# A change to a kernel

A Trainium2 kernel in raw Bass for eight cores. Each change is traced through the code before it is run; then its result is given, and at the end why.

## The inputs

From the reference program:

~~~python
kernel_name = 'mk_sandwich_d1_jaxref_2048_734a41'
def setup_inputs(seed: int = 0):
    np.random.seed(seed)
    _w = jnp.asarray
    def _L0_attn_setup():
        import jax, jax.numpy as jnp
        import numpy as np
        B, S, D, H = (2, 2048, 2048, 16)
        HD = D // H
        key = jax.random.key(seed)
        ks = jax.random.split(key, 5)
        scale = 0.02
        return {'hidden_states': jax.random.normal(ks[0], (B, S, D), dtype=jnp.float32), 'Wqkv_w': jax.random.normal(ks[1], (3 * D, D), dtype=jnp.float32) * scale, 'Wqkv_b': jax.random.normal(ks[2], (3 * D,), dtype=jnp.float32) * scale, 'out_w': jax.random.normal(ks[3], (D, D), dtype=jnp.float32) * scale, 'out_b': jax.random.normal(ks[4], (D,), dtype=jnp.float32) * scale}
    _L0_attn_in = _L0_attn_setup()
    def _L0_ffn_setup():
        import jax, jax.numpy as jnp
        import numpy as np
        LHS_BITS = 8
        RHS_BITS = 8
        def fake_quant(x, bits, axes):
            qmax = 2.0 ** (bits - 1) - 1.0
            amax = jnp.max(jnp.abs(x), axis=axes, keepdims=True)
            scale = jnp.where(amax > 0, amax / qmax, jnp.ones_like(amax))
            q = jnp.clip(jnp.round(x / scale), -qmax, qmax) * scale
            return x + jax.lax.stop_gradient(q - x)
        key = jax.random.key(seed)
        k1, k2, k3 = jax.random.split(key, 3)
        B, S, D, F = (4, 2048, 2048, 2048)
        x = jax.random.normal(k1, (B, S, D), dtype=jnp.float32)
        kernel = jax.random.normal(k2, (D, F), dtype=jnp.float32) * (1.0 / np.sqrt(D))
        bias = jax.random.normal(k3, (F,), dtype=jnp.float32) * 0.02
        return {'x': x, 'kernel': kernel, 'bias': bias}
    _L0_ffn_in = _L0_ffn_setup()
    _d = {
        "L0_attn_hidden_states": _L0_attn_in["hidden_states"],
        "L0_attn_Wqkv_w": _L0_attn_in["Wqkv_w"],
        "L0_attn_Wqkv_b": _L0_attn_in["Wqkv_b"],
        "L0_attn_out_w": _L0_attn_in["out_w"],
        "L0_attn_out_b": _L0_attn_in["out_b"],
        "L0_ffn_kernel": _L0_ffn_in["kernel"],
        "L0_ffn_bias": _L0_ffn_in["bias"],
    }
    _x0 = _d["L0_attn_hidden_states"]
    _d["L0_attn_hidden_states"] = jax.random.normal(jax.random.fold_in(jax.random.key(seed), 1), (4, 4096, 2048), dtype=_x0.dtype)
    del _x0
    return _d
~~~

## The kernel

This version passes the check below. Parts that the changes do not touch are left out, as marked.

~~~python
import numpy as np
from contextlib import ExitStack
import concourse.bass as bass
import concourse.mybir as mybir
from concourse.bass_utils import run_bass_kernel_spmd
F32 = mybir.dt.float32
BF16 = mybir.dt.bfloat16
I32 = mybir.dt.int32
AF = mybir.ActivationFunctionType
OP = mybir.AluOpType
AX = mybir.AxisListType.X
B, S, D, H, HD = 4, 4096, 2048, 16, 128
TA, TO = 4096, 2048
# ... lines 14 to 23 stand in the diff
DEN_G = 4
NT = 64
HEADROOM = 60.0
ROUND = 12582912.0
def build_program():
    nc = bass.Bass("TRN2", target_bir_lowering=False)
    x_in = nc.dram_tensor("x", [TA, D], F32, kind="ExternalInput").ap()
    wqk = nc.dram_tensor("wqk", [128, 32 * 2048], F32, kind="ExternalInput").ap()
    wv_d = nc.dram_tensor("wv", [128, 4 * 8192], F32, kind="ExternalInput").ap()
    wo_d = nc.dram_tensor("wo", [128, 16 * 2048], F32, kind="ExternalInput").ap()
    kern_d = nc.dram_tensor("kern", [128, 16 * 2048], F32, kind="ExternalInput").ap()
    kernT_d = nc.dram_tensor("kernT", [128, 16 * 2048], F32, kind="ExternalInput").ap()
    bqkv_d = nc.dram_tensor("bqkv", [128, 48], F32, kind="ExternalInput").ap()
    bvrow_d = nc.dram_tensor("bvrow", [1, 2048], F32, kind="ExternalInput").ap()
    obrow_d = nc.dram_tensor("obrow", [1, 2048], F32, kind="ExternalInput").ap()
    fbrow_d = nc.dram_tensor("fbrow", [1, 2048], F32, kind="ExternalInput").ap()
    out_d = nc.dram_tensor("out", [TO, D], F32, kind="ExternalOutput").ap()
    khh = nc.dram_tensor("khh", [H, 128, TA], BF16, kind="Internal").ap()
    vhh = nc.dram_tensor("vhh", [32, 128, 2048], BF16, kind="Internal").ap()
    qhh = nc.dram_tensor("qhh", [H, 128, TO], BF16, kind="Internal").ap()
    ctxh = nc.dram_tensor("ctxh", [H, 128, TO], BF16, kind="Internal").ap()
# ... lines 45 to 51 stand in the diff
    E = ctx.enter_context
    def sem(name):
        return E(nc.semaphore(name))
# ... lines 55 to 72 stand in the diff
    sk_ld = sem("sk_ld")
    k_ld, v_ld, q_ld = pair("k_ld"), pair("v_ld"), pair("q_ld")
    kern_ld, kern_q = sem("kern_ld"), sem("kern_q")
    s_mm, p_exp, pv_mm, ctx_ev = sem("s_mm"), sem("p_exp"), sem("pv_mm"), sem("ctx_ev")
    acc_ok, den_ok, den_mm, den_ev = sem("acc_ok"), sem("den_ok"), sem("den_mm"), sem("den_ev")
    ctx_st = [sem("ctx_st%d" % i) for i in range(4)]
    wo_ld = [sem("wo_ld%d" % i) for i in range(4)]
    ob_ld, bq_ld, ct_ld = sem("ob_ld"), sem("bq_ld"), pair("ct_ld")
    xr_ld = [sem("xr_ld%d" % i) for i in range(4)]
    out_mm, ffn_mm, xqt_mm, xqt_ev = sem("out_mm"), sem("ffn_mm"), sem("xqt_mm"), sem("xqt_ev")
    var_ok, rstd_ok, nm_ok, t_ok = sem("var_ok"), sem("rstd_ok"), sem("nm_ok"), sem("t_ok")
    m3_ok, c_ok, inv_ok, cs_ok, q_ok = sem("m3_ok"), sem("c_ok"), sem("inv_ok"), sem("cs_ok"), sem("q_ok")
    z_ev, zs_ok, zr_ok, ab_ok, u_ok = sem("z_ev"), sem("zs_ok"), sem("zr_ok"), sem("ab_ok"), sem("u_ok")
    out_ok, out_st = sem("out_ok"), pair("out_st")
    ones_f = E(nc.sbuf_tensor("ones_f", [1, 128], F32))
    ones_rbf = E(nc.sbuf_tensor("ones_rbf", [1, 128], BF16))
    epsv = E(nc.sbuf_tensor("epsv", [128, 1], F32))
    bqkv = E(nc.sbuf_tensor("bqkv_sb", [128, 48], F32))
    smal = E(nc.sbuf_tensor("smal", [128, 16], F32))
    sm1 = E(nc.sbuf_tensor("sm1", [1, 16], F32))
    skT = E(nc.sbuf_tensor("skT", [128, 16], F32))
    skpT = E(nc.sbuf_tensor("skpT", [128, 16], F32))
# ... lines 95 to 130 stand in the diff
    psO = [ps3.enter_context(nc.psum_tensor("psO0", [128, 512], F32)),
# ... lines 132 to 147 stand in the diff
    ctxt0 = st3a.enter_context(nc.sbuf_tensor("ctxt0", [128, 2048], BF16))
    st3 = ExitStack()
    A3 = st3.enter_context
    Kh = [A3(nc.sbuf_tensor("Kh0", [128, 4096], BF16))]
    Vh = [A3(nc.sbuf_tensor("Vh0", [128, 4096], BF16))]
    Qh = [A3(nc.sbuf_tensor("Qh0", [128, 2048], BF16))]
# ... lines 154 to 157 left out
    Kh.append(A3(nc.sbuf_tensor("Kh1", [128, 4096], BF16)))
    Vh.append(A3(nc.sbuf_tensor("Vh1", [128, 4096], BF16)))
    Qh.append(A3(nc.sbuf_tensor("Qh1", [128, 2048], BF16)))
    negc.append(A3(nc.sbuf_tensor("negc1", [128, 2048], BF16)))
    P = [A3(nc.sbuf_tensor("P%d" % i, [128, 3072 if i < 5 else 1536], BF16)) for i in range(6)]
# ... lines 163 to 168 left out
    st3.close()
    st4 = ExitStack()
    A4 = st4.enter_context
    wob = [A4(nc.sbuf_tensor("wob%d" % i, [128, 8192], BF16)) for i in range(3)] + [wob3]
    ctxt = [ctxt0, A4(nc.sbuf_tensor("ctxt1", [128, 2048], BF16))]
    xt = [A4(nc.sbuf_tensor("xt%d" % i, [128, 2048], BF16)) for i in range(4)]
    xc = A4(nc.sbuf_tensor("xc", [128, 2048], F32))
    xq = A4(nc.sbuf_tensor("xq", [128, 2048], BF16))
    xqT = A4(nc.sbuf_tensor("xqT", [128, 2048], BF16))
# ... lines 178 to 197 left out
    st4.close()
    st3a.close()
    def sync_program(e):
        def load_ctx(i):
            e.dma_start(ctxt[i % 2][:].rearrange("p (h t) -> p h t", h=H),
                        ctxh[:, :, i * 128:(i + 1) * 128].transpose([1, 0, 2])).then_inc(ct_ld[i % 2], 16)
# ... lines 204 to 249 stand in the diff
            p = h % 2
            if h >= 2:
                e.wait_ge(pv_mm, 4 * NG * (h - 1))
            e.dma_start(Kh[p][:], khh[h][:, :]).then_inc(k_ld[p], 16)
            e.dma_start(Vh[p][:], vhh[:, :, h * 128:(h + 1) * 128].transpose([1, 0, 2])).then_inc(v_ld[p], 16)
            e.dma_start(Qh[p][:], qhh[h][:, :]).then_inc(q_ld[p], 16)
            e.dma_start(negc[p][0:96:32, :], nch[h:h + 1, :].broadcast_to([3, TO])).then_inc(q_ld[p], 16)
        load_head(0)
        e.dma_start(SKb[:], sksh.rearrange("(o f) -> o f", o=1).broadcast_to([128, 2048])).then_inc(sk_ld, 16)
        e.dma_start(RSKb[:], skrh.rearrange("(o f) -> o f", o=1).broadcast_to([128, 2048])).then_inc(sk_ld, 16)
        for t in range(NT):
# ... lines 261 to 265 left out
            if qt == 0 and h + 1 < H:
# ... lines 267 to 273 left out
        e.dma_start(bqB[:], bqh.broadcast_to([128, 2048])).then_inc(bq_ld, 16)
# ... lines 275 to 282 left out
        for i in range(12, 16):
            store_out(i)
        e.wait_ge(out_st[0], 128)
        e.wait_ge(out_st[1], 128)
    def gpsimd_program(e):
        e.memset(ident[:], 1.0)
# ... lines 289 to 304 stand in the diff
        def load_wo(fg):
            e.dma_start(wob[fg][:].rearrange("p (dc f) -> p dc f", dc=16),
                        wo_v[:, :, fg * 512:(fg + 1) * 512]).then_inc(wo_ld[fg], 16)
        load_wo(3)
        e.wait_ge(pv_mm, 4 * NG * 15)
# ... lines 310 to 312 left out
        load_wo(2)
        e.wait_ge(stage_end, 8)
        e.dma_start(obr[0:128:32, :], obrow_d.rearrange("o (r f) -> (o r) f", r=4)).then_inc(ob_ld, 16)
        for i in range(16):
            if i >= 4:
# ... lines 318 to 376 stand in the diff
            t, g = n // NG, n % NG
            h = t // 4
            if g == 0:
                if t >= 2:
                    e.wait_ge(ctx_ev, t - 1)
                if t % 4 == 0:
                    e.wait_ge(v_ld[h % 2], 16 * (h // 2 + 1))
            for j in range(G_CHUNKS[g]):
                kc = G_FIRST[g] + j
                col = j * 512 + (G_CHUNKS[g - 1] * 512 if g % 2 else 0)
                mm = e.matmul(psO[t % 2][:], Vh[h % 2][:, kc * 128:(kc + 1) * 128], P[g // 2][:, col:col + 512],
                              start=(kc == 0), stop=(kc == 31), skip_group_check=True)
            mm.then_inc(pv_mm, 1)
        n = 0
        for t in range(NT):
# ... lines 392 to 396 left out
            for g in range(NG):
                if n >= 2:
                    e.wait_ge(p_exp, n - 1)
                if t >= 1 and g == DEN_G:
                    e.wait_ge(den_ok, t)
                    e.matmul(psS[n % 2][:, 1024:1536], onesm[:], accb[:], start=True, stop=True).then_inc(den_mm, 1)
                if t >= 1 and g == DEN_G + 2:
                    e.wait_ge(den_ev, t)
                for j in range(G_CHUNKS[g]):
                    r = 32 * j
                    e.matmul(psS[n % 2][:, j * 512:(j + 1) * 512], onesm[r:r + 1, :],
                             negc[p][r:r + 1, qt * 512:(qt + 1) * 512], start=True, stop=False)
                for j in range(G_CHUNKS[g]):
                    kc = G_FIRST[g] + j
                    mm = e.matmul(psS[n % 2][:, j * 512:(j + 1) * 512], Kh[p][:, kc * 128:(kc + 1) * 128],
                                  Qh[p][:, qt * 512:(qt + 1) * 512], start=False, stop=True)
                mm.then_inc(s_mm, 1)
# ... lines 414 to 420 left out
        e.matmul(psS[0][:, 1024:1536], onesm[:], accb[:], start=True, stop=True).then_inc(den_mm, 1)
# ... lines 422 to 424 left out
        for i in range(18):
            if i < 16:
# ... lines 427 to 429 left out
                for fg in range(4):
                    r = 32 * fg
                    e.matmul(psY[:, fg * 512:(fg + 1) * 512], onesm[r:r + 1, :], obr[r:r + 1, :],
                             start=True, stop=False, tile_position=(r, 0))
                for fg in range(4):
                    e.wait_ge(wo_ld[fg], 16)
                    for dc in range(DC):
                        mm = e.matmul(psY[:, fg * 512:(fg + 1) * 512], ctxt[i % 2][:, dc * 128:(dc + 1) * 128],
                                      wob[fg][:, dc * 512:(dc + 1) * 512], start=False, stop=(dc == DC - 1))
                    mm.then_inc(out_mm, 1)
            if i >= 2:
                j = i - 2
                e.wait_ge(xqt_ev, 2 * (j + 1))
                for fg in range(4):
                    if j >= 1:
                        e.wait_ge(z_ev, 4 * (j - 1) + fg + 1)
                    for dc in range(DC):
                        mm = e.matmul(psF[:, fg * 512:(fg + 1) * 512], xqT[:, dc * 128:(dc + 1) * 128],
                                      kq[:, dc * 2048 + fg * 512:dc * 2048 + (fg + 1) * 512],
                                      start=(dc == 0), stop=(dc == DC - 1))
                    mm.then_inc(ffn_mm, 1)
            if 1 <= i <= 16:
# ... lines 452 to 454 left out
                for dc in range(DC):
                    tr = e.transpose(psQ[:, dc * 128:(dc + 1) * 128], xq[:, dc * 128:(dc + 1) * 128], ident[:])
                    if dc % 8 == 7:
                        tr.then_inc(xqt_mm, 1)
    def vector_program(v):
        v.memset(ones_f[:], 1.0)
        v.memset(ones_rbf[:], 1.0)
        v.memset(epsv[:], 1e-5)
# ... lines 463 to 472 stand in the diff
        v.reciprocal(skrT[:], skT[:])
# ... lines 474 to 577 stand in the diff
        def quant_kernel(h, step):
            if step == 0:
                v.wait_ge(kern_ld, 16 * (h + 1))
                v.tensor_mul(kst[:], kst[:], RSKb[:])
                v.drain()
            elif step == 1:
                v.tensor_scalar(kst[:], kst[:], ROUND, ROUND, OP.add, OP.subtract)
# ... lines 585 to 587 left out
        def normalise_context(t, slot):
# ... lines 589 to 593 left out
            v.reciprocal(rden[:], rden[:])
# ... lines 595 to 630 left out
        def stats(into, of, c):
            return v.bn_stats(into[:, c * 6:(c + 1) * 6], of[:, c * 512:(c + 1) * 512])
        def project_stats(i, c):
            if i < 16:
                v.wait_ge(out_mm, 4 * i + c + 1)
                stats(bnO, psY, c)
        def relu_scale(j):
            v.drain()
            v.reduce_max(zmax[:, 4:5], zmax[:, 0:4], axis=AX)
            v.drain()
            v.tensor_scalar(zmax[:, 5:6], zmax[:, 4:5], 1.0 / 127.0, 1e-30, OP.mult, OP.max)
            v.drain()
            v.reciprocal(zmax[:, 6:7], zmax[:, 5:6]).then_inc(zs_ok, 1)
        def input_scale(j):
# ... lines 645 to 649 left out
            v.reciprocal(amax[:, 1:2], amax[:, 0:1]).then_inc(inv_ok, 1)
            v.tensor_mul(sx[j % 2][:], amax[:, 0:1], r3[:, 1:2])
        def round_input(j):
# ... lines 653 to 655 left out
            v.tensor_scalar(xq[:], xc[:], ROUND, ROUND, OP.add, OP.subtract).then_inc(q_ok, 1)
# ... lines 657 to 662 left out
        def variances(i):
            v.drain()
            if i < 16:
                v.bn_aggr(mvO[:], bnO[:])
            if i >= 3:
                v.bn_aggr(mvZ[:], bnZ[:])
# ... lines 669 to 671 left out
            if i >= 3:
                v.tensor_scalar(var2[:, 1:2], mvZ[:, 1:2], zmax[:, 5:6], zmax[:, 5:6], OP.mult, OP.mult)
            v.drain().then_inc(var_ok, 1)
        def evict_ffn(j, c):
            if 0 <= j < 16:
# ... lines 677 to 680 left out
                v.scalar_tensor_tensor(z, psF[:, c * 512:(c + 1) * 512], sx[j % 2][:, 0:1],
                                       bqB[:, c * 512:(c + 1) * 512], OP.mult, OP.add).then_inc(z_ev, 1)
                v.drain()
                v.reduce_max(zmax[:, c:c + 1], z, axis=AX)
        for i in range(19):
# ... lines 686 to 703 left out
            if i < 16:
                v.scalar_tensor_tensor(nm[:], mvO[:, 0:1], -1.0, rstd2[:, 0:1], OP.mult, OP.mult).then_inc(nm_ok, 1)
            if j >= 0:
                v.tensor_mul(za[:], zmax[:, 5:6], rstd2[:, 1:2])
                v.drain()
                v.scalar_tensor_tensor(zb[:], mvZ[:, 0:1], -1.0, za[:], OP.mult, OP.mult).then_inc(ab_ok, 1)
            evict_ffn(i - 2, 1)
            if i < 16:
# ... lines 712 to 718 left out
                v.bn_aggr(mvX[:], bnX[:])
                v.drain()
                v.tensor_scalar_mul(m3[:], mvX[:, 0:1], -1.0).then_inc(m3_ok, 1)
            evict_ffn(i - 2, 2)
            if j >= 0:
                v.wait_ge(u_ok, j + 1)
# ... lines 725 to 770 stand in the diff
        for t in range(NT):
            h, qt = t // 4, t % 4
            for g in range(NG):
                s.wait_ge(s_mm, n + 1)
                if t >= 1 and g in (0, 4, 6, 8, 10):
# ... lines 776 to 778 left out
                s.activation(P[g // 2][:, col:col + w], psS[n % 2][:, 0:w], AF.Exp,
                             scale=SMS).then_inc(p_exp, 1)
# ... lines 781 to 784 left out
        for i in range(19):
            j = i - 3
            if 2 <= i <= 17:
                for k in range(2):
                    s.wait_ge(xqt_mm, 2 * (i - 2) + k + 1)
                    s.activation(xqT_v[:, k, :], psQ[:, k * 1024:(k + 1) * 1024], AF.Copy).then_inc(xqt_ev, 1)
            if j >= 0:
                s.wait_ge(zs_ok, j + 1)
                s.activation(zt[j % 2][:], zt[j % 2][:], AF.Relu, scale=zmax[:, 6:7]).then_inc(zr_ok, 1)
            if 1 <= i <= 16:
                s.wait_ge(inv_ok, i)
                s.activation(xc[:], xc[:], AF.Identity, scale=amax[:, 1:2]).then_inc(cs_ok, 1)
            if i < 16 or j >= 0:
                s.wait_ge(var_ok, i + 1)
                s.activation(rstd2[:], var2[:], AF.Ln, bias=epsv[:, 0:1])
                s.drain()
                s.activation(rstd2[:], rstd2[:], AF.Exp, scale=-0.5).then_inc(rstd_ok, 1)
            if i < 16:
                s.wait_ge(nm_ok, i + 1)
                s.activation(xc[:], psY[:], AF.Identity, bias=nm[:, 0:1], scale=rstd2[:, 0:1]).then_inc(t_ok, 1)
            if j >= 0:
                s.wait_ge(ab_ok, j + 1)
                s.activation(zt[j % 2][:], zq[:], AF.Identity, bias=zb[:, 0:1], scale=za[:, 0:1]).then_inc(u_ok, 1)
            if i < 16:
                s.wait_ge(m3_ok, i + 1)
                s.activation(xc[:], xt[i % 4][:], AF.Identity, bias=m3[:, 0:1])
                s.activation(r3[:, 0:1], mvX[:, 1:2], AF.Ln, bias=epsv[:, 0:1])
                s.drain()
                s.activation(r3[:, 1:2], r3[:, 0:1], AF.Exp, scale=-0.5).then_inc(c_ok, 1)
# ... lines 814 to 829 left out
    ctx.close()
    return nc
def _arrange(inputs):
# ... lines 833 to 851 left out
    bqkv = np.ascontiguousarray(bq[:6144].reshape(48, 128).T)
# ... lines 853 to 859 left out
def kernel(L0_attn_hidden_states, L0_attn_Wqkv_w, L0_attn_Wqkv_b,
# ... lines 861 to 868 left out
    for c in range(NCORE):
        seq, half = c // 2, c % 2
# ... lines 871 to 878 left out
    for c in range(NCORE):
        seq, half = c // 2, c % 2
        out[seq, half * 2048:(half + 1) * 2048, :] = res.results[c]["out"]
    return out
~~~

## The check

Each version is built for the chip and then run in the instruction-level simulator with its race detector on. The run must end, and the outputs must be finite and agree with the reference within bounds. A version can fail by a data race, a semaphore race, a deadlock, NaN or inf, wrong values, a read of memory that it has not written, or a refusal by the build. The simulator fills memory that was never written with NaN and refuses most reads of bytes that still belong to an earlier tile.

## Change 1, to the kernel above

~~~diff
--- before.py
+++ after.py
@@ -14,10 +14,15 @@
 DC = 16
 SMS = 0.08838834764831845
 NCORE = 8
-def n_tt(fc):
-    return 4 if fc < 16 else 8
-def tt_before(fc):
-    return 4 * fc if fc <= 16 else 64 + 8 * (fc - 16)
+def v_group(t, vg):
+    if vg >= 2:
+        return 256 + 32 * (vg - 2) + t
+    if t >= 16:
+        return 224 + 16 * vg + t - 16
+    return 4 * vg + t if t < 4 else 2 * t + vg
+def v_count(n):
+    return n if n < 32 else n - 192
+Q0, K0 = 32, 96
 G_CHUNKS = [3, 3, 3, 3, 2, 3, 3, 3, 3, 3, 3]
 G_FIRST = [sum(G_CHUNKS[:g]) for g in range(11)]
 NG = 11
@@ -45,7 +50,7 @@
     sksh = nc.dram_tensor("sksh", [2048], F32, kind="Internal").ap()
     skrh = nc.dram_tensor("skrh", [2048], F32, kind="Internal").ap()
     nqh = nc.dram_tensor("nqh", [H, TO], BF16, kind="Internal").ap()
-    mkh = nc.dram_tensor("mkh", [H, 1], F32, kind="Internal").ap()
+    mkh = nc.dram_tensor("mkh", [4, 32], F32, kind="Internal").ap()
     nch = nc.dram_tensor("nch", [H, TO], BF16, kind="Internal").ap()
     bqh = nc.dram_tensor("bqh", [1, 2048], BF16, kind="Internal").ap()
     ctx = ExitStack()
@@ -55,18 +60,20 @@
     def pair(name):
         return [sem(name + "0"), sem(name + "1")]
     stage_end = sem("stage_end")
-    bias_ld = sem("bias_ld")
-    kt_ld, kt_max = pair("kt_ld"), pair("kt_max")
+    bias_ld, fb_ld = sem("bias_ld"), sem("fb_ld")
+    kt_ld, kt_max = pair("kt_ld"), sem("kt_max")
     skale_ok, skale_st = sem("skale_ok"), sem("skale_st")
     const_ok, fbias_ok, fbias_st = sem("const_ok"), sem("fbias_ok"), sem("fbias_st")
     x_ld = pair("x_ld")
-    ln1_v, ln1_s = sem("ln1_v"), sem("ln1_s")
-    ident_ok, ln1_end = sem("ident_ok"), sem("ln1_end")
+    ln1_v, ln1_s, ident_ok = sem("ln1_v"), sem("ln1_s"), sem("ident_ok")
     h1t_mm, h1t_ev = sem("h1t_mm"), sem("h1t_ev")
-    w_ld, wv_ld = pair("w_ld"), pair("wv_ld")
+    w_ld = pair("w_ld")
+    wv0_ld = [sem("wv0_ld%d" % i) for i in range(4)]
+    wv_ld = [None, sem("wv1_ld"), sem("wv2_ld"), sem("wv3_ld")]
     bv_ld = sem("bv_ld")
     proj_mm, proj_ev = sem("proj_mm"), sem("proj_ev")
-    q_st, k_st, v_st = pair("q_st"), pair("k_st"), pair("v_st")
+    qk_st = [sem("qk_st%d" % i) for i in range(4)]
+    v_st = pair("v_st")
     sq_ok, nrm_mm, nrm_ev = sem("sq_ok"), sem("nrm_mm"), sem("nrm_ev")
     nq_st, kmax_ok, mk_st, bnd_ld = pair("nq_st"), sem("kmax_ok"), sem("mk_st"), sem("bnd_ld")
     bnd_v, bnd_s, shift_ok, shift_st = sem("bnd_v"), sem("bnd_s"), sem("shift_ok"), sem("shift_st")
@@ -95,36 +102,33 @@
     skrT = E(nc.sbuf_tensor("skrT", [128, 16], F32))
     onesm = E(nc.sbuf_tensor("onesm", [128, 128], BF16))
     ident = E(nc.sbuf_tensor("ident", [128, 128], BF16))
-    st12 = ExitStack()
-    wfc = [st12.enter_context(nc.sbuf_tensor("wfc0", [128, 2048], BF16)),
-           st12.enter_context(nc.sbuf_tensor("wfc1", [128, 2048], BF16))]
-    h1fm = st12.enter_context(nc.sbuf_tensor("h1fm", [128, 16 * 4096], BF16))
     st1 = ExitStack()
     A1 = st1.enter_context
-    xst = [A1(nc.sbuf_tensor("xst0", [128, 2048], F32)), A1(nc.sbuf_tensor("xst1", [128, 2048], F32))]
-    h1t = [A1(nc.sbuf_tensor("h1t0", [128, 2048], BF16)), A1(nc.sbuf_tensor("h1t1", [128, 2048], BF16))]
+    h1fm = A1(nc.sbuf_tensor("h1fm", [128, 16 * 4096], BF16))
+    wvb = [A1(nc.sbuf_tensor("wvb0", [128, 8192], BF16)), A1(nc.sbuf_tensor("wvb1", [128, 8192], BF16))]
+    wfc = [A1(nc.sbuf_tensor("wfc0", [128, 2048], BF16)), A1(nc.sbuf_tensor("wfc1", [128, 2048], BF16))]
+    bvB = A1(nc.sbuf_tensor("bvB", [128, 2048], BF16))
+    qk = [A1(nc.sbuf_tensor("qk%d" % i, [128, 512], BF16)) for i in range(4)]
+    sq = [A1(nc.sbuf_tensor("sq%d" % i, [128, 512], BF16)) for i in range(4)]
+    vst = [A1(nc.sbuf_tensor("vst0", [128, 512], BF16)), A1(nc.sbuf_tensor("vst1", [128, 512], BF16))]
+    nqrow = [A1(nc.sbuf_tensor("nqrow0", [128, 512], BF16)), A1(nc.sbuf_tensor("nqrow1", [128, 512], BF16))]
+    nk2 = A1(nc.sbuf_tensor("nk2", [128, 32], F32))
+    bn1 = A1(nc.sbuf_tensor("bn1", [128, 24], F32))
+    mv1 = [A1(nc.sbuf_tensor("mv10", [128, 2], F32)), A1(nc.sbuf_tensor("mv11", [128, 2], F32))]
+    nm1 = [A1(nc.sbuf_tensor("nm10", [128, 1], F32)), A1(nc.sbuf_tensor("nm11", [128, 1], F32))]
+    rs1 = [A1(nc.sbuf_tensor("rs10", [128, 2], F32)), A1(nc.sbuf_tensor("rs11", [128, 2], F32))]
+    st1x = ExitStack()
+    xst = [st1x.enter_context(nc.sbuf_tensor("xst0", [128, 2048], F32)),
+           st1x.enter_context(nc.sbuf_tensor("xst1", [128, 2048], F32))]
+    h1t = st1x.enter_context(nc.sbuf_tensor("h1t", [128, 2048], BF16))
+    st1x.close()
     ktst = [A1(nc.sbuf_tensor("ktst0", [128, 2048], F32)), A1(nc.sbuf_tensor("ktst1", [128, 2048], F32))]
-    sqtr = A1(nc.sbuf_tensor("sqtr", [128, 2048], BF16))
-    bqu = A1(nc.sbuf_tensor("bqu", [1, 2048], I32))
-    bq_bf = A1(nc.sbuf_tensor("bq_bf", [1, 2048], BF16))
+    fb_row, bq_row = ktst[0][0:1, :], ktst[1][0:1, 0:1024].bitcast(BF16)
+    kmax = A1(nc.sbuf_tensor("kmax", [128, 9], F32))
+    bndq = A1(nc.sbuf_tensor("bndq", [128, 256], BF16))
+    bnd = A1(nc.sbuf_tensor("bnd", [128, 256], F32))
+    shift = A1(nc.sbuf_tensor("shift", [128, 256], BF16))
     st1.close()
-    st2 = ExitStack()
-    A2 = st2.enter_context
-    wvb = A2(nc.sbuf_tensor("wvb0", [128, 8192], BF16))
-    bvB = A2(nc.sbuf_tensor("bvB", [128, 2048], BF16))
-    kout = [A2(nc.sbuf_tensor("kout0", [128, 4096], BF16)), A2(nc.sbuf_tensor("kout1", [128, 4096], BF16))]
-    qout = [A2(nc.sbuf_tensor("qout0", [128, 2048], BF16)), A2(nc.sbuf_tensor("qout1", [128, 2048], BF16))]
-    vst = [A2(nc.sbuf_tensor("vst0", [128, 512], BF16)), A2(nc.sbuf_tensor("vst1", [128, 512], BF16))]
-    sqbuf = A2(nc.sbuf_tensor("sqbuf", [128, 4096], BF16))
-    nqrow = [A2(nc.sbuf_tensor("nqrow0", [1, 1024], BF16)), A2(nc.sbuf_tensor("nqrow1", [1, 1024], BF16))]
-    bv_bf = A2(nc.sbuf_tensor("bv_bf", [1, 2048], BF16))
-    nk2 = A2(nc.sbuf_tensor("nk2", [128, 128], F32))
-    kmax = A2(nc.sbuf_tensor("kmax", [128, 1], F32))
-    bndq = A2(nc.sbuf_tensor("bndq", [128, 256], BF16))
-    bnd = A2(nc.sbuf_tensor("bnd", [128, 256], F32))
-    shift = A2(nc.sbuf_tensor("shift", [128, 256], BF16))
-    st2.close()
-    st12.close()
     ps3 = ExitStack()
     psS = [ps3.enter_context(nc.psum_tensor("psS0", [128, 1536], F32)),
            ps3.enter_context(nc.psum_tensor("psS1", [128, 1536], F32))]
@@ -132,16 +136,16 @@
            ps3.enter_context(nc.psum_tensor("psO1", [128, 512], F32))]
     ps3.close()
     ps1 = ExitStack()
-    psT = [ps1.enter_context(nc.psum_tensor("psT0", [128, 2048], BF16)),
-           ps1.enter_context(nc.psum_tensor("psT1", [128, 2048], BF16))]
+    psT = ps1.enter_context(nc.psum_tensor("psT", [128, 2048], BF16))
+    psN = [ps1.enter_context(nc.psum_tensor("psN0", [128, 512], F32)),
+           ps1.enter_context(nc.psum_tensor("psN1", [128, 512], F32))]
     ps1.close()
     psY = E(nc.psum_tensor("psY", [128, 2048], F32))
     ps4 = ExitStack()
     psQ = ps4.enter_context(nc.psum_tensor("psQ", [128, 2048], BF16))
     ps4.close()
     psF = E(nc.psum_tensor("psF", [128, 2048], F32))
-    psB = [psF[:, 0:512], psF[:, 512:1024]]
-    quart = [(psY, 0), (psY, 512), (psY, 1024), (psY, 1536)]
+    psB = [psF[:, k * 512:(k + 1) * 512] for k in range(4)]
     st3a = ExitStack()
     kq = st3a.enter_context(nc.sbuf_tensor("kq", [128, 16 * 2048], BF16))
     wob3 = st3a.enter_context(nc.sbuf_tensor("wob3", [128, 8192], BF16))
@@ -204,46 +208,95 @@
         def store_out(j):
             e.wait_ge(out_ok, j + 1)
             e.dma_start(out_d[j * 128:(j + 1) * 128, :], zt[j % 2][:]).then_inc(out_st[j % 2], 16)
+        def load_x(i):
+            if i >= 2:
+                e.wait_ge(ln1_s, i - 1)
+            e.dma_start(xst[i % 2][:], x_in[i * 128:(i + 1) * 128, :]).then_inc(x_ld[i % 2], 16)
+        def store_v(t, vg):
+            m = v_count(v_group(t, vg))
+            e.wait_ge(proj_ev, v_group(t, vg) + 1)
+            e.dma_start(vhh[t][:, vg * 512:(vg + 1) * 512], vst[m % 2][:]).then_inc(v_st[m % 2], 16)
+        def store_norms(head):
+            e.wait_ge(nrm_ev, head + 1)
+            e.dma_start(nqh[head:head + 1, :].rearrange("o (r f) -> (o r) f", r=4),
+                        nqrow[head % 2][0:128:32, :]).then_inc(nq_st[head % 2], 16)
+        load_x(0)
+        load_x(1)
         e.dma_start(bqkv[:], bqkv_d[:]).then_inc(bias_ld, 16)
-        for j in range(16):
-            if j >= 2:
-                e.wait_ge(kt_max[j % 2], j // 2)
-            e.dma_start(ktst[j % 2][:], kernT_d[:, j * 2048:(j + 1) * 2048]).then_inc(kt_ld[j % 2], 16)
-        e.wait_ge(kt_max[0], 8)
-        e.wait_ge(kt_max[1], 8)
-        e.dma_start(ktst[0][0:1, :], fbrow_d[:]).then_inc(bias_ld, 16)
-        e.wait_ge(fbias_ok, 1)
-        e.dma_start(bqh[:], bq_bf[:]).then_inc(fbias_st, 16)
-        e.wait_ge(fbias_st, 16)
-        for i in range(32):
-            if i < 2:
-                e.wait_ge(fbias_ok, 1)
-            else:
-                e.wait_ge(ln1_v, 2 * (i - 1))
-            e.dma_start(xst[i % 2][:], x_in[i * 128:(i + 1) * 128, :]).then_inc(x_ld[i % 2], 16)
-        for k in range(2 * H):
-            e.wait_ge(nrm_ev, 2 * (k + 1))
-            e.dma_start(nqh[k // 2:k // 2 + 1, (k % 2) * 1024:(k % 2) * 1024 + 1024],
-                        nqrow[k % 2][:]).then_inc(nq_st[k % 2], 16)
+        for k in range(4):
+            e.wait_ge(wv0_ld[k], 16)
+        load_x(2)
+        load_x(3)
+        e.wait_ge(wv_ld[1], 16)
+        load_x(4)
+        for t in range(4):
+            store_v(t, 0)
+        load_x(5)
+        for t in range(4):
+            store_v(t, 1)
+        for t in range(4, 16):
+            if t + 2 < 16:
+                load_x(t + 2)
+            store_v(t, 0)
+            store_v(t, 1)
+        load_x(16)
+        load_x(17)
+        for fc in range(16):
+            for tt in range(4):
+                n = Q0 + 4 * fc + tt
+                e.wait_ge(proj_ev, n + 1)
+                e.dma_start(qhh[fc, :, tt * 512:(tt + 1) * 512], qk[n % 4][:]).then_inc(qk_st[n % 4], 16)
+            if fc + 18 < 32:
+                load_x(fc + 18)
+            if fc >= 1:
+                store_norms(fc - 1)
+        for fc in range(16):
+            if fc == 0:
+                e.wait_ge(ln1_s, 32)
+            if fc >= 2:
+                e.wait_ge(kt_max, fc - 1)
+            e.dma_start(ktst[fc % 2][:], kernT_d[:, fc * 2048:(fc + 1) * 2048]).then_inc(kt_ld[fc % 2], 16)
+            for tt in range(8):
+                n = K0 + 8 * fc + tt
+                e.wait_ge(proj_ev, n + 1)
+                e.dma_start(khh[fc, :, tt * 512:(tt + 1) * 512], qk[n % 4][:]).then_inc(qk_st[n % 4], 16)
+            if fc == 0:
+                store_norms(15)
+        e.wait_ge(kt_max, 16)
+        e.dma_start(fb_row, fbrow_d[:]).then_inc(fb_ld, 16)
+        e.wait_ge(skale_ok, 1)
+        e.dma_start(sksh.rearrange("(c p) -> p c", p=128), skpT[:],
+                    allow_slow_non_contiguous=True).then_inc(skale_st, 16)
+        e.dma_start(skrh.rearrange("(c p) -> p c", p=128), skrT[:],
+                    allow_slow_non_contiguous=True).then_inc(skale_st, 16)
         e.wait_ge(kmax_ok, 1)
-        e.dma_start(mkh.rearrange("h o -> o h"), nk2[0:1, 0:16]).then_inc(mk_st, 16)
-        e.wait_ge(nq_st[0], 256)
-        e.wait_ge(nq_st[1], 256)
+        e.dma_start(mkh[:], nk2[0:128:32, :]).then_inc(mk_st, 16)
+        e.wait_ge(nq_st[0], 128)
+        e.wait_ge(nq_st[1], 128)
         e.dma_start(bndq[:], nqh.rearrange("h (b f) -> (h b) f", b=8)).then_inc(bnd_ld, 16)
         e.wait_ge(mk_st, 16)
         for head in range(H):
-            e.dma_start(kmax[head * 8:(head + 1) * 8, :],
-                        mkh[head:head + 1, :].broadcast_to([8, 1])).then_inc(bnd_ld, 16)
+            e.dma_start(kmax[head * 8:(head + 1) * 8, 0:8].rearrange("p (r c) -> p r c", r=4),
+                        mkh[:, 2 * head:2 * head + 2].partition_broadcast(8),
+                        allow_slow_non_contiguous=True).then_inc(bnd_ld, 16)
+        for t in range(16, 32):
+            store_v(t, 0)
+        e.wait_ge(fbias_ok, 1)
+        e.dma_start(bqh[:], bq_row).then_inc(fbias_st, 16)
         e.wait_ge(shift_ok, 1)
         e.dma_start(nch.rearrange("h (b f) -> (h b) f", b=8), shift[:]).then_inc(shift_st, 16)
-        e.wait_ge(shift_st, 16)
-        e.wait_ge(k_st[0], 128)
-        e.wait_ge(k_st[1], 128)
-        e.wait_ge(q_st[0], 128)
-        e.wait_ge(q_st[1], 128)
+        for t in range(16, 32):
+            store_v(t, 1)
+        for vg in (2, 3):
+            for t in range(32):
+                store_v(t, vg)
+        for k in range(4):
+            e.wait_ge(qk_st[k], 16 * 48)
         e.wait_ge(v_st[0], 16 * 64)
         e.wait_ge(v_st[1], 16 * 64)
         e.wait_ge(skale_st, 32)
+        e.wait_ge(fbias_st, 16)
+        e.wait_ge(shift_st, 16)
         e.drain().then_inc(stage_end, 1)
         e.wait_ge(stage_end, 5)
         def load_head(h):
@@ -289,16 +342,20 @@
         e.drain()
         e.affine_select(ident[:], ident[:], [[-1, 128]], OP.is_equal, 0.0, base=0,
                         channel_multiplier=1).then_inc(ident_ok, 1)
+        for k in range(4):
+            e.dma_start(wvb[0][:, k * 2048:(k + 1) * 2048], wv_d[:, k * 2048:(k + 1) * 2048]).then_inc(wv0_ld[k], 16)
+        e.dma_start(bvB[:], bvrow_d[:].broadcast_to([128, 2048])).then_inc(bv_ld, 16)
+        e.wait_ge(x_ld[1], 32)
+        e.dma_start(wvb[1][:], wv_d[:, 8192:16384]).then_inc(wv_ld[1], 16)
+        e.wait_ge(x_ld[0], 16 * 7)
         for fc in range(32):
             if fc >= 2:
-                e.wait_ge(proj_mm, tt_before(fc - 1))
+                e.wait_ge(proj_mm, Q0 + 4 * (fc - 1) if fc <= 17 else K0 + 8 * (fc - 17))
             e.dma_start(wfc[fc % 2][:], wqk[:, fc * 2048:(fc + 1) * 2048]).then_inc(w_ld[fc % 2], 16)
-        e.wait_ge(ln1_end, 1)
-        e.dma_start(bv_bf[:], bvrow_d[:]).then_inc(bv_ld, 16)
-        for vg in range(4):
-            if vg >= 1:
-                e.wait_ge(proj_mm, 192 + 4 + 32 * vg)
-            e.dma_start(wvb[:], wv_d[:, vg * 8192:(vg + 1) * 8192]).then_inc(wv_ld[vg % 2], 16)
+        e.wait_ge(proj_mm, v_group(31, 0) + 1)
+        e.dma_start(wvb[0][:], wv_d[:, 2 * 8192:3 * 8192]).then_inc(wv_ld[2], 16)
+        e.wait_ge(proj_mm, v_group(31, 1) + 1)
+        e.dma_start(wvb[1][:], wv_d[:, 3 * 8192:]).then_inc(wv_ld[3], 16)
         e.drain().then_inc(stage_end, 1)
         e.wait_ge(stage_end, 5)
         wo_v = wo_d.rearrange("p (dc f) -> p dc f", dc=16)
@@ -318,59 +375,80 @@
                 e.wait_ge(out_ok, i - 3)
             e.dma_start(xt[i % 4][:], x_in[i * 128:(i + 1) * 128, :]).then_inc(xr_ld[i % 4], 16)
     def tensor_program(e):
+        def turn(i):
+            e.wait_ge(ln1_s, i + 1)
+            if i >= 1:
+                e.wait_ge(h1t_ev, i)
+            for dc in range(DC):
+                tr = e.transpose(psT[:, dc * 128:(dc + 1) * 128], h1t[:, dc * 128:(dc + 1) * 128], ident[:])
+            tr.then_inc(h1t_mm, 1)
+        def project_v(t, vg):
+            n = v_group(t, vg)
+            e.wait_ge(h1t_ev, t + 1)
+            if n >= 4:
+                e.wait_ge(proj_ev, n - 3)
+            for dc in range(DC):
+                if n == 0 and dc % 4 == 0:
+                    e.wait_ge(wv0_ld[dc // 4], 16)
+                mm = e.matmul(psB[n % 4], h1fm[:, dc * 4096 + t * 128:dc * 4096 + (t + 1) * 128],
+                              wvb[vg % 2][:, dc * 512:(dc + 1) * 512], start=(dc == 0), stop=(dc == DC - 1))
+            mm.then_inc(proj_mm, 1)
+        def project_qk(n, fc, tt):
+            e.wait_ge(proj_ev, n - 3)
+            for dc in range(DC):
+                mm = e.matmul(psB[n % 4], wfc[fc % 2][:, dc * 128:(dc + 1) * 128],
+                              h1fm[:, dc * 4096 + tt * 512:dc * 4096 + (tt + 1) * 512],
+                              start=(dc == 0), stop=(dc == DC - 1))
+            mm.then_inc(proj_mm, 1)
+        def norms(u):
+            e.wait_ge(sq_ok, u + 1)
+            if u >= 2:
+                e.wait_ge(nrm_ev, u - 1)
+            for k in range(4):
+                mm = e.matmul(psN[u % 2][32 * k:32 * k + 32, :], onesm[:, 0:32], sq[k][:],
+                              start=True, stop=True, tile_position=(0, 32 * k), skip_group_check=True)
+            mm.then_inc(nrm_mm, 1)
         e.wait_ge(ident_ok, 1)
-        for i in range(32):
-            e.wait_ge(ln1_v, 2 * i + 2)
-            if i >= 2:
-                e.wait_ge(h1t_ev, i - 1)
-            for dc in range(DC):
-                tr = e.transpose(psT[i % 2][:, dc * 128:(dc + 1) * 128],
-                                 h1t[i % 2][:, dc * 128:(dc + 1) * 128], ident[:])
-            tr.then_inc(h1t_mm, 1)
-        e.wait_ge(h1t_ev, 32)
-        def norm_rows(fc):
-            for tt in range(n_tt(fc)):
-                e.wait_ge(sq_ok, tt_before(fc) + tt + 1)
-                if tt_before(fc) + tt >= 4:
-                    e.wait_ge(nrm_ev, tt_before(fc) + tt - 3)
-                ps, off = quart[(tt_before(fc) + tt) % 4]
-                e.matmul(ps[:, off:off + 512], onesm[:], sqbuf[:, tt * 512:(tt + 1) * 512],
-                         start=True, stop=True).then_inc(nrm_mm, 1)
-        g = 0
-        for fc in range(32):
+        turn(0)
+        for t in range(4):
+            if t < 3:
+                turn(t + 1)
+            project_v(t, 0)
+        e.wait_ge(wv_ld[1], 16)
+        for t in range(4):
+            if t == 2:
+                turn(4)
+            project_v(t, 1)
+        for t in range(4, 16):
+            if t < 15:
+                turn(t + 1)
+            project_v(t, 0)
+            project_v(t, 1)
+        for fc in range(16):
             e.wait_ge(w_ld[fc % 2], 16 * (fc // 2 + 1))
-            for tt in range(n_tt(fc)):
-                g += 1
-                if g > 2:
-                    e.wait_ge(proj_ev, g - 2)
-                for dc in range(DC):
-                    mm = e.matmul(psB[g % 2], wfc[fc % 2][:, dc * 128:(dc + 1) * 128],
-                                  h1fm[:, dc * 4096 + tt * 512:dc * 4096 + (tt + 1) * 512],
-                                  start=(dc == 0), stop=(dc == DC - 1))
-                mm.then_inc(proj_mm, 1)
+            for tt in range(4):
+                project_qk(Q0 + 4 * fc + tt, fc, tt)
+            turn(16 + fc)
             if fc >= 1:
-                norm_rows(fc - 1)
-        norm_rows(31)
-        e.wait_ge(fbias_ok, 1)
-        e.wait_ge(bias_ld, 32)
-        e.wait_ge(bv_ld, 16)
-        for i in range(4):
-            g += 1
-            e.wait_ge(proj_ev, g - 2)
-            e.matmul(psB[g % 2], ones_rbf[0:1, :], bv_bf[0:1, i * 512:(i + 1) * 512],
-                     start=True, stop=True).then_inc(proj_mm, 1)
-        for vg in range(4):
-            e.wait_ge(wv_ld[vg % 2], 16 * (vg // 2 + 1))
-            for tc in range(32):
-                g += 1
-                e.wait_ge(proj_ev, g - 2)
-                e.matmul(psB[g % 2], onesm[:], bvB[:, vg * 512:(vg + 1) * 512],
-                         start=True, stop=False, skip_group_check=True)
-                for dc in range(DC):
-                    mm = e.matmul(psB[g % 2], h1fm[:, dc * 4096 + tc * 128:dc * 4096 + (tc + 1) * 128],
-                                  wvb[:, dc * 512:(dc + 1) * 512],
-                                  start=False, stop=(dc == DC - 1), skip_group_check=True)
-                mm.then_inc(proj_mm, 1)
+                norms(fc - 1)
+        for fc in range(16):
+            e.wait_ge(w_ld[fc % 2], 16 * (8 + fc // 2 + 1))
+            if fc == 0:
+                e.wait_ge(h1t_ev, 32)
+            for half in range(2):
+                for tt in range(4 * half, 4 * half + 4):
+                    project_qk(K0 + 8 * fc + tt, fc, tt)
+                norms(15 + 2 * fc + half)
+        for t in range(16, 32):
+            project_v(t, 0)
+            if t == 16:
+                norms(47)
+        for t in range(16, 32):
+            project_v(t, 1)
+        for vg in (2, 3):
+            e.wait_ge(wv_ld[vg], 16)
+            for t in range(32):
+                project_v(t, vg)
         e.drain().then_inc(stage_end, 1)
         e.wait_ge(stage_end, 5)
         def values(n):
@@ -463,10 +541,81 @@
         v.memset(smal[:], 0.0)
         v.memset(onesm[:], 1.0)
         v.memset(sm1[:], 0.0).then_inc(const_ok, 1)
-        for j in range(16):
-            v.wait_ge(kt_ld[j % 2], 16 * (j // 2 + 1))
-            v.reduce_max(skT[:, j:j + 1], ktst[j % 2][:], axis=AX,
-                         apply_absolute_value=True).then_inc(kt_max[j % 2], 1)
+        def layer_norm(i):
+            v.wait_ge(x_ld[i % 2], 16 * (i // 2 + 1))
+            if i >= 2:
+                v.wait_ge(ln1_s, i - 1)
+            for c in range(4):
+                v.bn_stats(bn1[:, c * 6:(c + 1) * 6], xst[i % 2][:, c * 512:(c + 1) * 512])
+            v.drain()
+            v.bn_aggr(mv1[i % 2][:], bn1[:])
+            v.drain()
+            v.tensor_scalar_mul(nm1[i % 2][:], mv1[i % 2][:, 0:1], -1.0).then_inc(ln1_v, 1)
+            v.drain()
+        def evict_v(t, vg):
+            n = v_group(t, vg)
+            m = v_count(n)
+            if m >= 2:
+                v.wait_ge(v_st[m % 2], 16 * (m // 2))
+            v.wait_ge(proj_mm, n + 1)
+            v.tensor_add(vst[m % 2][:], psB[n % 4], bvB[:, vg * 512:(vg + 1) * 512]).then_inc(proj_ev, 1)
+        def evict_qk(n, fc):
+            if n >= Q0 + 4:
+                v.wait_ge(qk_st[n % 4], 16 * ((n - Q0) // 4))
+            v.wait_ge(proj_mm, n + 1)
+            v.tensor_scalar(qk[n % 4][:], psB[n % 4], bqkv[:, fc:fc + 1], None, OP.add).then_inc(proj_ev, 1)
+        def squares(u):
+            if u >= 1:
+                v.wait_ge(nrm_mm, u)
+            v.drain()
+            for k in range(4):
+                sqr = v.tensor_mul(sq[k][:], qk[k][:], qk[k][:])
+            sqr.then_inc(sq_ok, 1)
+        def keep_norms(u):
+            v.wait_ge(nrm_mm, u + 1)
+            if u < 16:
+                if u >= 2:
+                    v.wait_ge(nq_st[u % 2], 16 * (u // 2))
+                v.tensor_copy(nqrow[u % 2][:], psN[u % 2][:]).then_inc(nrm_ev, 1)
+            else:
+                v.reduce_max(nk2[:, u - 16:u - 15], psN[u % 2][:], axis=AX).then_inc(nrm_ev, 1)
+        layer_norm(0)
+        layer_norm(1)
+        layer_norm(2)
+        v.wait_ge(bv_ld, 16)
+        for t in range(4):
+            if t == 0:
+                layer_norm(3)
+            evict_v(t, 0)
+            if t == 2:
+                layer_norm(4)
+        for t in range(4):
+            if t == 2:
+                layer_norm(5)
+            evict_v(t, 1)
+        for t in range(4, 16):
+            if t + 2 < 16:
+                layer_norm(t + 2)
+            evict_v(t, 0)
+            evict_v(t, 1)
+        v.wait_ge(bias_ld, 16)
+        for fc in range(16):
+            layer_norm(16 + fc)
+            for tt in range(4):
+                evict_qk(Q0 + 4 * fc + tt, fc)
+            squares(fc)
+            if fc >= 1:
+                keep_norms(fc - 1)
+        for fc in range(16):
+            for half in range(2):
+                u = 16 + 2 * fc + half
+                for tt in range(4 * half, 4 * half + 4):
+                    evict_qk(K0 + 8 * fc + tt, 16 + fc)
+                squares(u)
+                keep_norms(u - 1)
+            v.wait_ge(kt_ld[fc % 2], 16 * (fc // 2 + 1))
+            v.reduce_max(skT[:, fc:fc + 1], ktst[fc % 2][:], axis=AX,
+                         apply_absolute_value=True).then_inc(kt_max, 1)
         v.drain()
         v.tensor_scalar_max(skT[:], skT[:], 1e-30)
         v.drain()
@@ -474,104 +623,38 @@
         v.drain()
         v.tensor_scalar_mul(skrT[:], skrT[:], 127.0)
         v.tensor_scalar_mul(skpT[:], skT[:], 1.0 / 127.0).then_inc(skale_ok, 1)
-        v.wait_ge(bias_ld, 32)
-        fb_r, t_r, a_r, u_r = ktst[0][0:1, :], xst[0][0:1, :], xst[1][0:1, :], bqu[0:1, :]
+        evict_v(16, 0)
+        keep_norms(47)
+        v.drain().then_inc(kmax_ok, 1)
+        evict_v(17, 0)
+        v.wait_ge(fb_ld, 16)
+        v.reduce_max(sm1[0:1, 0:1], fb_row, axis=AX, apply_absolute_value=True)
         v.drain()
-        v.reduce_max(sm1[0:1, 0:1], fb_r, axis=AX, apply_absolute_value=True)
+        v.tensor_scalar(sm1[0:1, 1:2], sm1[0:1, 0:1], 1.0 / 127.0, 1e-30, OP.mult, OP.max)
         v.drain()
-        v.tensor_scalar_max(sm1[0:1, 0:1], sm1[0:1, 0:1], 1e-30)
+        v.reciprocal(sm1[0:1, 2:3], sm1[0:1, 1:2])
         v.drain()
-        v.reciprocal(sm1[0:1, 1:2], sm1[0:1, 0:1])
+        v.tensor_scalar(fb_row, fb_row, sm1[0:1, 2:3], None, OP.mult)
+        evict_v(18, 0)
         v.drain()
-        v.tensor_scalar_mul(sm1[0:1, 2:3], sm1[0:1, 1:2], 127.0)
-        v.tensor_scalar_mul(sm1[0:1, 3:4], sm1[0:1, 0:1], -1.0 / 127.0)
+        v.tensor_scalar(fb_row, fb_row, ROUND, ROUND, OP.add, OP.subtract)
         v.drain()
-        v.tensor_scalar(t_r, fb_r, sm1[0:1, 2:3], None, OP.mult)
-        v.drain()
-        v.tensor_copy(u_r, t_r)
-        v.drain()
-        v.tensor_sub(a_r, t_r, u_r)
-        v.drain()
-        v.scalar_tensor_tensor(t_r, a_r, 0.5, u_r, OP.is_ge, OP.add)
-        v.drain()
-        v.scalar_tensor_tensor(a_r, a_r, -0.5, t_r, OP.is_lt, OP.subtract)
-        v.drain()
-        v.tensor_scalar(bq_bf[:], a_r, sm1[0:1, 3:4], None, OP.mult).then_inc(fbias_ok, 1)
-        def mean_var():
-            v.drain()
-            v.tensor_scalar_mul(smal[:, 2:3], smal[:, 1:2], 1.0 / 2048)
-            v.tensor_scalar_mul(smal[:, 3:4], smal[:, 0:1], 1.0 / 2048)
-            v.drain()
-            v.tensor_mul(smal[:, 4:5], smal[:, 2:3], smal[:, 2:3])
-            v.drain()
-            return v.tensor_sub(smal[:, 4:5], smal[:, 3:4], smal[:, 4:5])
-        for i in range(32):
-            v.wait_ge(x_ld[i % 2], 16 * (i // 2 + 1))
-            v.wait_ge(ln1_s, 2 * i + 1)
-            v.reduce_sum(smal[:, 1:2], xst[i % 2][:], axis=AX)
-            mean_var().then_inc(ln1_v, 1)
-            v.wait_ge(ln1_s, 2 * i + 2)
-            if i >= 2:
-                v.wait_ge(h1t_mm, i - 1)
-            v.scalar_tensor_tensor(smal[:, 7:8], smal[:, 2:3], -1.0, smal[:, 6:7], OP.mult, OP.mult)
-            v.drain()
-            v.tensor_scalar(h1t[i % 2][:], xst[i % 2][:], smal[:, 6:7], smal[:, 7:8],
-                            OP.mult, OP.add).then_inc(ln1_v, 1)
-        v.drain().then_inc(ln1_end, 1)
-        def norm_rows(fc):
-            head = fc % 16
-            for tt in range(n_tt(fc)):
-                if 1 <= head and fc < 16 and tt % 2 == 0:
-                    v.wait_ge(nq_st[tt // 2], 16 * head)
-                v.wait_ge(nrm_mm, tt_before(fc) + tt + 1)
-                ps, off = quart[(tt_before(fc) + tt) % 4]
-                if fc < 16:
-                    v.tensor_copy(nqrow[tt // 2][0:1, (tt % 2) * 512:(tt % 2 + 1) * 512],
-                                  ps[0:1, off:off + 512]).then_inc(nrm_ev, 1)
-                else:
-                    v.reduce_max(nk2[:, tt * 16 + head:tt * 16 + head + 1], ps[:, off:off + 512],
-                                 axis=AX).then_inc(nrm_ev, 1)
-        g = 0
-        for fc in range(32):
-            is_q = fc < 16
-            head = fc if is_q else fc - 16
-            p = head % 2
-            obuf = qout[p] if is_q else kout[p]
-            if head >= 2:
-                v.wait_ge((q_st if is_q else k_st)[p], 16 * (head // 2))
-            for tt in range(n_tt(fc)):
-                g += 1
-                v.wait_ge(proj_mm, g)
-                v.tensor_scalar(obuf[:, tt * 512:(tt + 1) * 512], psB[g % 2], bqkv[:, fc:fc + 1], None,
-                                OP.add).then_inc(proj_ev, 1)
-            if fc >= 1:
-                norm_rows(fc - 1)
-            v.drain()
-            for tt in range(n_tt(fc)):
-                v.tensor_mul(sqbuf[:, tt * 512:(tt + 1) * 512], obuf[:, tt * 512:(tt + 1) * 512],
-                             obuf[:, tt * 512:(tt + 1) * 512]).then_inc(sq_ok, 1)
-        norm_rows(31)
-        v.drain()
-        v.tensor_max(nk2[:, 0:64], nk2[:, 0:64], nk2[:, 64:128])
-        v.drain()
-        v.tensor_max(nk2[:, 0:32], nk2[:, 0:32], nk2[:, 32:64])
-        v.drain()
-        v.tensor_max(nk2[:, 0:16], nk2[:, 0:16], nk2[:, 16:32]).then_inc(kmax_ok, 1)
-        v.wait_ge(bnd_ld, 16 * 17)
-        v.tensor_scalar(bnd[:], bndq[:], kmax[:, 0:1], 1e-12, OP.mult, OP.max).then_inc(bnd_v, 1)
-        v.wait_ge(bnd_s, 1)
-        v.tensor_scalar(shift[:], bnd[:], -1.01, HEADROOM / SMS, OP.mult, OP.add).then_inc(shift_ok, 1)
-        for i in range(4):
-            g += 1
-            v.wait_ge(proj_mm, g)
-            v.tensor_scalar(bvB[:, i * 512:(i + 1) * 512], psB[g % 2], 1.0 / 128.0, None,
-                            OP.mult).then_inc(proj_ev, 1)
-        for n in range(128):
-            g += 1
-            if n >= 2:
-                v.wait_ge(v_st[n % 2], 16 * (n // 2))
-            v.wait_ge(proj_mm, g)
-            v.tensor_copy(vst[n % 2][:], psB[g % 2]).then_inc(proj_ev, 1)
+        v.tensor_scalar(bq_row, fb_row, sm1[0:1, 1:2], None, OP.mult).then_inc(fbias_ok, 1)
+        for t in range(19, 32):
+            evict_v(t, 0)
+            if t == 24:
+                v.wait_ge(bnd_ld, 16 * 17)
+                v.reduce_max(kmax[:, 8:9], kmax[:, 0:8], axis=AX)
+                v.drain()
+                v.tensor_scalar(bnd[:], bndq[:], kmax[:, 8:9], 1e-12, OP.mult, OP.max).then_inc(bnd_v, 1)
+            if t == 28:
+                v.wait_ge(bnd_s, 1)
+                v.tensor_scalar(shift[:], bnd[:], -1.01, HEADROOM / SMS, OP.mult, OP.add).then_inc(shift_ok, 1)
+        for t in range(16, 32):
+            evict_v(t, 1)
+        for vg in (2, 3):
+            for t in range(32):
+                evict_v(t, vg)
         v.drain().then_inc(stage_end, 1)
         v.wait_ge(stage_end, 5)
         v.wait_ge(sk_ld, 32)
@@ -725,46 +808,29 @@
                 v.tensor_add(zt[j % 2][:], zt[j % 2][:], xt[j % 4][:]).then_inc(out_ok, 1)
             evict_ffn(i - 2, 3)
     def scalar_program(s):
-        def rstd():
-            s.activation(smal[:, 5:6], smal[:, 4:5], AF.Ln, bias=epsv[:, 0:1])
-            s.drain()
-            return s.activation(smal[:, 6:7], smal[:, 5:6], AF.Exp, scale=-0.5)
         h1fm_v = h1fm[:].rearrange("p (c t) -> p c t", c=16)
-        def move_h1(i):
-            s.wait_ge(h1t_mm, i + 1)
-            s.activation(h1fm_v[:, :, i * 128:(i + 1) * 128], psT[i % 2][:].rearrange("p (c t) -> p c t", c=16),
-                         AF.Copy).then_inc(h1t_ev, 1)
-        s.wait_ge(skale_ok, 1)
-        s.dma_start(sksh.rearrange("(c p) -> p c", p=128), skpT[:],
-                    allow_slow_non_contiguous=True).then_inc(skale_st, 16)
-        s.dma_start(skrh.rearrange("(c p) -> p c", p=128), skrT[:],
-                    allow_slow_non_contiguous=True).then_inc(skale_st, 16)
-        for i in range(32):
-            s.wait_ge(x_ld[i % 2], 16 * (i // 2 + 1))
+        s.wait_ge(const_ok, 1)
+        for i in range(33):
+            if i < 32:
+                rs, nm_i = rs1[i % 2], nm1[i % 2]
+                s.wait_ge(ln1_v, i + 1)
+                s.activation(rs[:, 0:1], mv1[i % 2][:, 1:2], AF.Ln, bias=epsv[:, 0:1])
+                s.drain()
+                s.activation(rs[:, 0:1], rs[:, 0:1], AF.Exp, scale=-0.5)
+                s.drain()
+                s.activation(rs[:, 1:2], nm_i[:], AF.Identity, scale=rs[:, 0:1])
+                s.drain()
             if i >= 1:
-                s.wait_ge(ln1_v, 2 * i - 1)
-            s.wait_ge(const_ok, 1)
-            s.activation(sqtr[:], xst[i % 2][:], AF.Square, accum_out=smal[:, 0:1]).then_inc(ln1_s, 1)
-            s.wait_ge(ln1_v, 2 * i + 1)
-            rstd().then_inc(ln1_s, 1)
+                s.wait_ge(h1t_mm, i)
+            if i < 32:
+                s.activation(h1t[:], xst[i % 2][:], AF.Identity, bias=rs[:, 1:2], scale=rs[:, 0:1]).then_inc(ln1_s, 1)
             if i >= 1:
-                move_h1(i - 1)
-        move_h1(31)
-        for fc in range(32):
-            head = fc if fc < 16 else fc - 16
-            s.wait_ge(proj_ev, tt_before(fc + 1))
-            if fc < 16:
-                s.dma_start(qhh[head][:, :], qout[head % 2][:]).then_inc(q_st[head % 2], 16)
-            else:
-                s.dma_start(khh[head][:, :], kout[head % 2][:]).then_inc(k_st[head % 2], 16)
+                s.activation(h1fm_v[:, :, (i - 1) * 128:i * 128], psT[:].rearrange("p (c t) -> p c t", c=16),
+                             AF.Copy).then_inc(h1t_ev, 1)
         s.wait_ge(bnd_v, 1)
         s.activation(bnd[:], bnd[:], AF.Ln)
         s.drain()
         s.activation(bnd[:], bnd[:], AF.Exp, scale=0.5).then_inc(bnd_s, 1)
-        for n in range(128):
-            s.wait_ge(proj_ev, 192 + 4 + n + 1)
-            vg, tc = n // 32, n % 32
-            s.dma_start(vhh[tc][:, vg * 512:(vg + 1) * 512], vst[n % 2][:]).then_inc(v_st[n % 2], 16)
         s.drain().then_inc(stage_end, 1)
         s.wait_ge(stage_end, 5)
         n = 0
~~~

### Trace

1. The diff, hunk by hunk.
   - Constants: `v_group`, `v_count`, `Q0, K0 = 32, 96` renumber the PSUM groups.
   - DRAM: `mkh` becomes [4, 32].
   - Semaphores: new `fb_ld`, single `kt_max`, `wv0_ld[4]`, `wv_ld[1..3]`, `qk_st[4]`. `ln1_end`, `q_st` and `k_st` go.
   - SBUF: stages 1 and 2 merge into `st1`. `xst` and `h1t` share addresses with `ktst`, `kmax`, `bndq`, `bnd`, `shift`.
   - PSUM: one `psT` and two `psN`; `psB` becomes four banks of `psF`.
   - Sync: x loads, V stores, Q/K stores, norm rows, kernel rows and bounds in one new order.
   - GpSimd: earlier V weights, new waits.
   - Tensor: `turn`, `project_v`, `project_qk`, `norms`.
   - Vector: `layer_norm`, `evict_v`, `evict_qk`, `squares`, `keep_norms`, and the bias quantisation by `ROUND`.
   - Scalar: one 33-trip loop for rstd, `h1t` and `psT` eviction; its DMAs move to sync.

2. Does SBUF hold it? In bytes per partition: h1fm 131072, wvb 32768, wfc 8192, bvB 4096, qk 4096, sq 4096, vst 2048, nqrow 2048, which make 188416. Statistics tiles add about 416 with 32-byte rounding. `xst` and `h1t` add 20480. The persistent small tiles add about 1824. The total is about 211136 against the about 208 KiB that the Trainium skill's SBUF page leaves after the DMA scratch. The second occupant of the overlay (16384 + about 2112) is smaller than 20480. It fits.

3. PSUM: `psT` is 4 KiB (banks 0-1), `psN` banks 2-3, closed before `psY`, which aliases them in a later stage. `psF` follows at banks 4-7. `psB[n % 4]` is one bank each, and `e.wait_ge(proj_ev, n - 3)` covers group n-4. The four `norms` matmuls write separate quadrants of one bank; the PSUM page makes zero regions per bank and quadrant, so the four `start=True` do not disturb each other.

4. Numbering: V(0..3,0) are n=0..3, V(0..3,1) n=4..7, then 2t+vg gives 8..31, Q 32..95, K 96..223, V(16..31,0) 224..239, V(16..31,1) 240..255, and the rest 256..319. PE and Vector loops visit this order. `v_count(224)` = 32 and `v_count(319)` = 127, so 64 stores per `v_st`, matching `16 * 64`. `qk_st` gets 192/4 = 48 stores each, matching `16 * 48`.

5. Statistics, by hand. `layer_norm(i)` drains between `bn_stats`, `bn_aggr` and the negation, then raises `ln1_v` to i+1. Scalar trip i waits for `s.wait_ge(ln1_v, i + 1)`, computes `rs`, waits `h1t_mm >= i`, writes `h1t` (raising `ln1_s` to i+1), and only afterwards copies `psT` of block i-1 into `h1fm`, raising `h1t_ev` to i. `xst[i%2]` is refilled at `ln1_s >= i-1`, after block i-2 was read. The buffers are safe; what remains is progress.

6. The important dependency: `h1t_ev >= t+1`, which `project_v(t, vg)` awaits, comes out of scalar trip t+1. Within that trip the wait `ln1_v >= t+2` precedes the copy. Therefore `project_v(t, ...)` needs `layer_norm(t+1)`, one block ahead. Does Vector always run that far ahead before it waits on the projection?

7. First trips. `project_v(0,0)` needs `layer_norm(1)`: done before the loop. t=1 needs layer_norm(2), also done. t=2 needs layer_norm(3), called at `if t == 0`. t=3 needs layer_norm(4), called after `evict_v(2, 0)` and before `evict_v(3, 0)`. Its x block is loaded: sync passes `wv_ld[1]`, whose DMA needs only x3, and `load_x(4)` needs `ln1_s >= 3`. Then `evict_v(2,0)` needs the store of m=0, issued right after `load_x(4)`. These trips run.

8. Middle trip t=8: Vector calls `layer_norm(10)`, then `evict_v(8, 0)`. The projection needs layer_norm(9), called at t=7. `load_x(10)` needs `ln1_s >= 9`, which turn(7) allows. It runs. t=14 needs layer_norm(15), called at t=13.

9. Last trip t=15. Vector's guard is `if t + 2 < 16: layer_norm(t + 2)`, so the last call in this loop is layer_norm(15) at t=13, leaving `ln1_v` at 16. Vector then reaches `evict_v(15, 0)`: n = 30, `v.wait_ge(proj_mm, 31)`. PE reaches `project_v(15, 0)`: `e.wait_ge(h1t_ev, 16)`. The sixteenth `h1t_ev` belongs to scalar trip i=16, which first executes `s.wait_ge(ln1_v, 17)`. The seventeenth `ln1_v` belongs to `layer_norm(16)`, the first line of `for fc in range(16): layer_norm(16 + fc)`, behind `evict_v(15, 0)` on the same in-order Vector stream.

10. Could anything else break that circle? `ln1_v` is incremented only in `layer_norm`, `h1t_ev` only by Scalar's copy, and `proj_mm` only by PE. Scalar trip 15 copies block 14, giving `h1t_ev` 15; block 15 is not copied there. Sync waits too: `store_v(15, 0)` awaits `proj_ev >= 31`, and `load_x(16)` stands behind it, so even the input of layer_norm(16) is never requested. GpSimd awaits `proj_mm` for its third `wfc` load. The circle is Vector → PE → Scalar → Vector, and it does not depend on timing.

11. Remaining places, briefly. `squares(u)` waits for norms(u-1), which PE issues without needing squares(u); `keep_norms(u-1)` follows. `keep_norms(15)` awaits `nq_st[1] >= 112`, seven stores, all issued by then. `ktst` overwrites `xst` only after `ln1_s >= 32`. `mkh` holds column 2·head+half, rows 32k, and `kmax` gathers eight values per head; `bnd_ld` counts 17 DMAs. `fb_row` is loaded after `kt_max >= 16`. Whether the AP helpers `bitcast` and `partition_broadcast` take these operands is not settled by the Trainium skill; nothing in their shapes looks wrong ([1, 1024] F32 viewed as [1, 2048] BF16; [4, 2] repeated to [8, 4, 2]).

12. Weighing: the buffers, counts and banks examined hold. The stop at block 15 is certain on every schedule and comes early, before any Q projection. Vector awaits a projection of token block 15, which awaits a copy that Scalar has placed behind the statistics of block 16, which Vector has placed after that projection. A small chance of a build refusal remains. The forecast is a deadlock.

Verdict before the run: it deadlocks (chance of passing: 3 in 100).

### Result

The version deadlocked.

~~~text
DeadlockException: Deadlock detected!
simulate(): machine quiescent with 5 timeline(s) still parked — deadlock:
  Core 0: PE waits for ACT, ACT waits for DVE, DVE waits for PE.
  Core 0: PE is stuck at I-2116 (EventSemaphore, just before kernel.py:393): h1t_ev (Sem117) is 15 and must be >= 16. ACT I-22565 (Activation, kernel.py:828) would add 1, but comes 9 instructions after I-22556, where ACT is stuck; 16 more instructions would add to it.
  Core 0: ACT is stuck at I-22556 (EventSemaphore, just before kernel.py:817): ln1_v (Sem113) is 16 and must be >= 17. DVE I-17763 (TensorScalarPtr, kernel.py:553) would add 1, but comes 15 instructions after I-17748, where DVE is stuck; 15 more instructions would add to it.
  Core 0: DVE is stuck at I-17748 (EventSemaphore, just before kernel.py:561): proj_mm (Sem128) is 30 and must be >= 31. PE I-2133 (Matmult, kernel.py:393) would add 1, but comes 17 instructions after I-2116, where PE is stuck; 289 more instructions would add to it.
  Core 0: PL is stuck at I-1183 (EventSemaphore, just before kernel.py:354): proj_mm (Sem128) is 30 and must be >= 36. PE I-2133 (Matmult, kernel.py:393) would add 1, but comes 17 instructions after I-2116, where PE is stuck; 289 more instructions would add to it.
  Core 0: SP is stuck at I-142 (EventSemaphore, just before kernel.py:218): proj_ev (Sem129) is 30 and must be >= 31. DVE I-17749 (TensorTensor, kernel.py:561) would add 1, but comes 1 instruction after I-17748, where DVE is stuck; 289 more instructions would add to it.
~~~

## Why change 1 failed

Another version passed the same check. Against the failing version (the hunks that bear on the fault; one other is left out):

~~~diff
--- before.py
+++ after.py
@@ -809,8 +811,14 @@
             evict_ffn(i - 2, 3)
     def scalar_program(s):
         h1fm_v = h1fm[:].rearrange("p (c t) -> p c t", c=16)
+        def move_h1(i):
+            s.wait_ge(h1t_mm, i + 1)
+            s.activation(h1fm_v[:, :, i * 128:(i + 1) * 128], psT[:].rearrange("p (c t) -> p c t", c=16),
+                         AF.Copy).then_inc(h1t_ev, 1)
         s.wait_ge(const_ok, 1)
         for i in range(33):
+            if i >= 16:
+                move_h1(i - 1)
             if i < 32:
                 rs, nm_i = rs1[i % 2], nm1[i % 2]
                 s.wait_ge(ln1_v, i + 1)
@@ -824,9 +832,8 @@
                 s.wait_ge(h1t_mm, i)
             if i < 32:
                 s.activation(h1t[:], xst[i % 2][:], AF.Identity, bias=rs[:, 1:2], scale=rs[:, 0:1]).then_inc(ln1_s, 1)
-            if i >= 1:
-                s.activation(h1fm_v[:, :, (i - 1) * 128:i * 128], psT[:].rearrange("p (c t) -> p c t", c=16),
-                             AF.Copy).then_inc(h1t_ev, 1)
+            if 1 <= i < 16:
+                move_h1(i - 1)
         s.wait_ge(bnd_v, 1)
         s.activation(bnd[:], bnd[:], AF.Ln)
         s.drain()
~~~

The message names a three-engine cycle. PE, in `project_v(15, 0)`, waits at `e.wait_ge(h1t_ev, t + 1)` for 16. The sixteenth increment is Scalar's copy of block 15, which the loop places at the end of trip i=16, behind `s.wait_ge(ln1_v, i + 1)`, that is 17. The seventeenth `ln1_v` comes from `layer_norm(16)`. Vector reaches that only in `layer_norm(16 + fc)`, after `evict_v(15, 0)`, whose `v.wait_ge(proj_mm, n + 1)` with n = 30 wants 31 and has 30. That matmul group is the one PE cannot start.

Up to t = 13 the call `layer_norm(t + 2)` kept Vector far enough ahead. The guard `if t + 2 < 16` ends that lead at block 15. SP and PL are held behind the cycle.

The repair runs `move_h1(i - 1)` first in the trip for `i >= 16`, so block 15 needs only `h1t_mm` at 16, which PE raises in `turn(15)`, before `project_v(14, 0)`. The cycle is cured, not hidden.

The deciding rule comes from the code: each engine meets its waits in program order. These are real semaphore waits in every schedule, and the Trainium skill's page on debugging hangs lists an unsatisfiable set of waits as a cause. A chip would hang too (not run).

The trace in hindsight. The forecast was right. Step 9 decided it, building on step 6, where `project_v(t, ...)` was shown to need `layer_norm(t+1)`. Its values recur in the message: `h1t_ev` 16, `ln1_v` 17, `proj_mm` 31. Step 10's sync wait, `proj_ev >= 31`, recurs as well. 

The result settles step 7's and step 8's claims that the earlier trips run, since `proj_mm` reached 30. Step 11 left `bitcast` and `partition_broadcast` open, and step 12 a build refusal. The program was built and ran into the stop, which closes both as to the build. Step 11's later stages were not reached in this run. The trace named no second fault.

To carry over. When one engine's in-order loop copies out block i-1 only after waiting for the statistics of block i, check that the producer of those statistics runs a block ahead at every phase boundary, especially where a guard such as `t + 2 < 16` stops the lookahead.
